# Timing of the probability transposes in the main loop of a fused cross-attention and FFN kernel

A Trainium2 kernel in Tile, reviewed for correctness before it was run.

## The reference

~~~python
import numpy as np
import jax
import jax.numpy as jnp
def _softmax(x, axis=-1):
    return jax.nn.softmax(x, axis=axis)
def _gelu(x):
    return jax.nn.gelu(x, approximate=True)
def _silu(x):
    return jax.nn.silu(x)
def _sigmoid(x):
    return jax.nn.sigmoid(x)
def _layernorm(x, axis=-1, eps=1e-05):
    m = jnp.mean(x, axis=axis, keepdims=True)
    v = jnp.var(x, axis=axis, keepdims=True)
    return (x - m) / jnp.sqrt(v + eps)
def _scatter_add(tgt, idx, src, axis=0):
    return tgt.at[idx].add(src)
def _segment_sum(src, seg, n):
    return jax.ops.segment_sum(src, seg, n)
kernel_name = 'mk_xattn_ffn_d1_seqx_r2_9b4629'
def setup_inputs(seed: int=0):
    np.random.seed(seed)
    _w = jnp.asarray
    def _rec_inputs():
        import jax
        import jax.numpy as jnp
        _rk = jax.random.key(seed)
        x = -0.000125 + 0.9999 * jax.random.normal(jax.random.fold_in(_rk, 1), (8, 1024, 512), jnp.float32)
        _lenS = 1024 - jax.random.randint(jax.random.fold_in(_rk, 7), (8,), 0, max(1, 1024 // 4) + 1, jnp.int32)
        _lenS2 = 64 - jax.random.randint(jax.random.fold_in(_rk, 8), (8,), 0, max(1, 64 // 4) + 1, jnp.int32)
        _ctx_768P = jax.random.normal(jax.random.fold_in(_rk, 11), (8, 16, 384), jnp.float32)
        _ctx_768c = jax.random.dirichlet(jax.random.fold_in(_rk, 511), 0.3 * jnp.ones((16,), jnp.float32), (8, 64))
        _ctx_768t = jnp.einsum('bsk,bkd->bsd', _ctx_768c, _ctx_768P)
        _ctx_768t = _ctx_768t * jax.lax.rsqrt(jnp.mean(jnp.square(_ctx_768t)) + 1e-12) * 0.953939
        ctx_768 = 0.00272024 + 0.999456 * (_ctx_768t + 0.3 * jax.random.normal(jax.random.fold_in(_rk, 611), (8, 64, 384), jnp.float32))
        return (x, ctx_768)
    x, ctx_768 = _rec_inputs()
    def _L0_xattn_setup():
        import jax, jax.numpy as jnp
        import numpy as np
        QUERY_DIM = 512
        CONTEXT_DIM = 384
        HEADS = 8
        DIM_HEAD = 64
        INNER = HEADS * DIM_HEAD
        key = jax.random.key(seed)
        ks = jax.random.split(key, 7)
        B, S, L = (8, 2048, 77)
        x = jax.random.normal(ks[0], (B, S, QUERY_DIM), dtype=jnp.float32)
        context = jax.random.normal(ks[1], (B, L, CONTEXT_DIM), dtype=jnp.float32)
        Wq = jax.random.normal(ks[2], (QUERY_DIM, INNER), dtype=jnp.float32) * QUERY_DIM ** (-0.5)
        Wk = jax.random.normal(ks[3], (CONTEXT_DIM, INNER), dtype=jnp.float32) * CONTEXT_DIM ** (-0.5)
        Wv = jax.random.normal(ks[4], (CONTEXT_DIM, INNER), dtype=jnp.float32) * CONTEXT_DIM ** (-0.5)
        Wo = jax.random.normal(ks[5], (INNER, QUERY_DIM), dtype=jnp.float32) * INNER ** (-0.5)
        bo = jax.random.normal(ks[6], (QUERY_DIM,), dtype=jnp.float32) * 0.01
        return {'x': x, 'context': context, 'Wq': Wq, 'Wk': Wk, 'Wv': Wv, 'Wo': Wo, 'bo': bo}
    _L0_xattn_all = _L0_xattn_setup()
    _L0_xattn_in = {k: v for k, v in _L0_xattn_all.items() if k in ('Wq', 'Wk', 'Wv', 'Wo', 'bo')}
    del _L0_xattn_all
    def _L0_ffn_setup():
        import jax, jax.numpy as jnp
        import numpy as np
        HIDDEN = 512
        INNER = 2048
        def _weight_quant(w):
            scale = 1.0 / jnp.clip(jnp.mean(jnp.abs(w)), 1e-05)
            wq = jnp.clip(jnp.round(w * scale), -1.0, 1.0) / scale
            return w + jax.lax.stop_gradient(wq - w)
        def _act_quant(x):
            scale = 127.0 / jnp.clip(jnp.max(jnp.abs(x), axis=-1, keepdims=True), 1e-05)
            xq = jnp.clip(jnp.round(x * scale), -128.0, 127.0) / scale
            return x + jax.lax.stop_gradient(xq - x)
        def _bitlinear(x, w):
            return jnp.einsum('bsi,oi->bso', _act_quant(x), _weight_quant(w))
        key = jax.random.key(seed)
        k0, k1, k2, k3 = jax.random.split(key, 4)
        x = jax.random.normal(k0, (4, 1024, HIDDEN), dtype=jnp.float32)
        w_gate = jax.random.normal(k1, (INNER, HIDDEN), dtype=jnp.float32) / np.sqrt(HIDDEN)
        w_up = jax.random.normal(k2, (INNER, HIDDEN), dtype=jnp.float32) / np.sqrt(HIDDEN)
        w_down = jax.random.normal(k3, (HIDDEN, INNER), dtype=jnp.float32) / np.sqrt(INNER)
        return {'x': x, 'w_gate': w_gate, 'w_up': w_up, 'w_down': w_down}
    _L0_ffn_all = _L0_ffn_setup()
    _L0_ffn_in = {k: v for k, v in _L0_ffn_all.items() if k in ('w_gate', 'w_up', 'w_down')}
    del _L0_ffn_all
    return {'x': x, 'ctx_768': ctx_768, 'L0_xattn_Wq': _L0_xattn_in['Wq'], 'L0_xattn_Wk': _L0_xattn_in['Wk'], 'L0_xattn_Wv': _L0_xattn_in['Wv'], 'L0_xattn_Wo': _L0_xattn_in['Wo'], 'L0_xattn_bo': _L0_xattn_in['bo'], 'L0_ffn_w_gate': _L0_ffn_in['w_gate'], 'L0_ffn_w_up': _L0_ffn_in['w_up'], 'L0_ffn_w_down': _L0_ffn_in['w_down']}
def reference(x, ctx_768, L0_xattn_Wq, L0_xattn_Wk, L0_xattn_Wv, L0_xattn_Wo, L0_xattn_bo, L0_ffn_w_gate, L0_ffn_w_up, L0_ffn_w_down):
    import jax
    import jax.numpy as jnp
    def _L0_xattn_ref(x, context, Wq, Wk, Wv, Wo, bo):
        import jax, jax.numpy as jnp
        import numpy as np
        QUERY_DIM = 512
        CONTEXT_DIM = 384
        HEADS = 8
        DIM_HEAD = 64
        INNER = HEADS * DIM_HEAD
        B, S, _ = x.shape
        L = context.shape[1]
        scale = DIM_HEAD ** (-0.5)
        q = (x @ Wq).reshape(B, S, HEADS, DIM_HEAD).transpose(0, 2, 1, 3)
        k = (context @ Wk).reshape(B, L, HEADS, DIM_HEAD).transpose(0, 2, 1, 3)
        v = (context @ Wv).reshape(B, L, HEADS, DIM_HEAD).transpose(0, 2, 1, 3)
        attn = jnp.einsum('bhsd,bhld->bhsl', q, k) * scale
        attn = jax.nn.softmax(attn, axis=-1)
        out = jnp.einsum('bhsl,bhld->bhsd', attn, v)
        out = out.transpose(0, 2, 1, 3).reshape(B, S, INNER)
        return out @ Wo + bo
    def _L0_ffn_ref(x, w_gate, w_up, w_down):
        import jax, jax.numpy as jnp
        import numpy as np
        HIDDEN = 512
        INNER = 2048
        def _weight_quant(w):
            scale = 1.0 / jnp.clip(jnp.mean(jnp.abs(w)), 1e-05)
            wq = jnp.clip(jnp.round(w * scale), -1.0, 1.0) / scale
            return w + jax.lax.stop_gradient(wq - w)
        def _act_quant(x):
            scale = 127.0 / jnp.clip(jnp.max(jnp.abs(x), axis=-1, keepdims=True), 1e-05)
            xq = jnp.clip(jnp.round(x * scale), -128.0, 127.0) / scale
            return x + jax.lax.stop_gradient(xq - x)
        def _bitlinear(x, w):
            return jnp.einsum('bsi,oi->bso', _act_quant(x), _weight_quant(w))
        gate = jax.nn.silu(_bitlinear(x, w_gate))
        up = _bitlinear(x, w_up)
        return _bitlinear(gate * up, w_down)
    x = x + _L0_xattn_ref(_layernorm(x, axis=-1), ctx_768, L0_xattn_Wq, L0_xattn_Wk, L0_xattn_Wv, L0_xattn_Wo, L0_xattn_bo)
    x = x + _L0_ffn_ref(_layernorm(x, axis=-1), L0_ffn_w_gate, L0_ffn_w_up, L0_ffn_w_down)
    return x
_drawn_inputs = setup_inputs
def setup_inputs(seed=0):
    import zlib
    import numpy as np
    out = dict(_drawn_inputs(seed))
    spreads = {}
    factors = {'L0_xattn_bo': 5.807}
    for name, (base, spread) in spreads.items():
        noise = np.random.default_rng([zlib.crc32(name.encode()), seed]).standard_normal(out[name].shape)
        drawn = base * np.exp(spread * noise) if base else spread * noise
        out[name] = jnp.asarray(drawn.astype(out[name].dtype))
    for name, factor in factors.items():
        out[name] = (out[name] * factor).astype(out[name].dtype)
    return out
~~~

## The kernel before

This version deadlocked:

~~~text
DeadlockException: Deadlock detected!
Tile p_a9_1344 (needed by I-1390, InstTensorCopy from kernel.py::396) is waiting for a slot of tag 'p' of pool 'apool' (bufs=2); all of that tag's slots are held by p_a7_1199, p_a8_1343.
If the tiles on a line above must be live at the same time, raise bufs= for their tag or give some of them another tag.
  line 970, in kernel: with _tile.TileContext(nc) as tc:
~~~

Parts that the change does not touch are left out, as marked.

~~~python
from contextlib import ExitStack
import concourse.bass as bass
import concourse.tile as tile
from concourse import mybir
from concourse.bass import ts
from concourse.masks import make_identity
from concourse._compat import with_exitstack
F32 = mybir.dt.float32
BF16 = mybir.dt.bfloat16
U16 = mybir.dt.uint16
FP8 = mybir.dt.float8e4
AF = mybir.ActivationFunctionType
ALU = mybir.AluOpType
AX = mybir.AxisListType
PSUM = bass.MemoryType.PSUM
ET = mybir.EngineType
ALL = {ET.PE, ET.Activation, ET.DVE, ET.Pool, ET.SP}
P = 128
HEADS = 8
EPS = 1e-5
CLIP = 1e-5
MAGIC = 12582912.0
# ... lines 23 to 37 left out
):
    nc = tc.nc
    B, S, D = x.shape
    L, C = context.shape[1:]
    FF = w_gate.shape[0]
    ND = D // P
    NC = C // P
    NF = FF // P
    NS = FF // 512
    BL = B * L
    NT = S // P
    NQ = NT // 2
    NU = B * NT
    LEAD = 6
    HALF = FF // 2
    assert D == 512 and L * 2 == P and D == HEADS * 64 and BL == 512
    const = ctx.enter_context(tc.tile_pool(name="const", bufs=1))
    apool = ctx.enter_context(tc.tile_pool(name="apool", bufs=1))
    small = ctx.enter_context(tc.tile_pool(name="small", bufs=4))
    fpool = ctx.enter_context(tc.tile_pool(name="fpool", bufs=2))
    psum = ctx.enter_context(tc.tile_pool(name="psum", bufs=1, space=PSUM))
    ctx.enter_context(tc.manual_schedule(engines=ALL))
    rounds = {"product": [6, 7], "bank": [0, 1, 2, 3, 4], "weights": [5], "x": [6], "z": [7], "y": [7]}
    def next_bank(kind, name):
        n = rounds[kind].pop(0)
        rounds[kind].append(n)
        return psum.tile([P, 512], F32, tag=f"bank_{n}", name=name)
# ... lines 65 to 70 left out
    ident = const.tile([P, P], F32, name="ident")
    make_identity(nc, ident)
    ident_b = const.tile([P, P], BF16, name="ident_b")
    nc.vector.tensor_copy(ident_b, ident)
    magic = const.tile([P, 1], F32, name="magic")
    nc.vector.memset(magic, MAGIC)
    minus_magic = const.tile([P, 1], F32, name="minus_magic")
    nc.vector.memset(minus_magic, -MAGIC)
    neg_half = const.tile([P, 3], F32, name="neg_half")
    nc.gpsimd.memset(neg_half, -0.5)
    wq_t = const.tile([P, ND, D], F32, name="wq_t")
    wo_sb = const.tile([P, ND, D], F32, name="wo_sb")
    bo_sb = const.tile([P, D], F32, name="bo_sb")
    k_t = const.tile([P, ND, BL], F32, name="k_t")
    v_t = const.tile([P, ND, BL], F32, name="v_t")
    wg_t = const.tile([P, NF, ND // 2, P], U16, name="wg_t")
    arena = const.tile([P, 2 * ND * FF], BF16, name="arena")
# ... lines 88 to 94 left out
    )
    def every_other(pairs, e):
        return pairs.bitcast(FP8).rearrange("p (m e) -> p e m", e=2)[:, e]
    def in_chunks(whole):
        return whole.rearrange("q (c p e) -> q c e p", p=P, e=2)
    def as_chunks(row):
        return row.rearrange("q (c e p) -> q c e p", p=P, e=2)
    score_rooms = [const.tile([P, ND, 512], F32, name=f"score_w_{i}") for i in range(3)]
    value_rooms = [const.tile([P, ND, D], F32, name=f"value_w_{i}") for i in range(3)]
    x_room = const.tile([P, 12 * D], F32, name="x_room")
    ones = x_room[:, 10 * D :][:, :P]
    nc.vector.memset(ones, 1.0)
    ln_room = const.tile([P, 4 * D], F32, name="ln_room")
    room = const.tile([P, 6 * D * 2], F32, name="room")
# ... lines 109 to 114 left out
    LATE = NU - 10
# ... lines 116 to 118 left out
    w_step = const.tile([P, 3], F32, name="w_step")
    w_scale = const.tile([P, 3], F32, name="w_scale")
# ... lines 121 to 141 left out
    def transpose_context(c):
        held["context", c] = pt = transposed(f"ctx_tp_{c}")
        for k in range(NC):
            n, d = (0, k) if c == NC else (1 + k, c)
            nc.tensor.transpose(pt[:, k, :], ctx_sb[:, n, ts(d, P)], ident)
    def copy_context(c, copy):
        frm = held["context", c][:, :NC, :]
        if c == NC:
            copy(ctx_t[:, :, : 2 * L], frm)
        else:
            copy(ctx_t[:, c, 2 * L :], frm.rearrange("p n m -> p (n m)"))
    early_cols, late_cols = slice(0, 2 * L), slice(2 * L, BL)
    def project_context(w_sb, j, cols, name):
        new = product if (name, j) in (("k_late", 0), ("k_late", 3)) else bank
        pm = new(f"{name}_{j}")[:, : cols.stop - cols.start]
        for c in range(NC):
# ... lines 158 to 162 left out
    def keep_busy(n):
        pm = product("busy")
        for _ in range(n):
            nc.tensor.matmul(pm[:, :P], lhsT=ones, rhs=ones, start=True, stop=True)
    def copy_projected(to, j, cols, name, copy):
        copy(to[:, j, cols], held[name, j])
    def transpose_wq(j):
        held["wq", j] = pt = transposed(f"wq_tp_{j}")
        for n in range(ND):
            nc.tensor.transpose(pt[:, n, :], wq_sb[:, n, ts(j, P)], ident)
    def centre_wq(j):
        row = held["wq", j].rearrange("p n m -> p (n m)")
        st = small.tile([P, 6], F32, tag="st", name=f"st_wq_{j}")
        nc.vector.bn_stats(st, row)
        mv = small.tile([P, 2], F32, tag="mv", name=f"mv_wq_{j}", bufs=8)
# ... lines 178 to 181 left out
    def score_products(two, c):
# ... lines 183 to 192 left out
        held["score", c] = pm
    def score_copies(two, c, h, copy):
        frm = held["score", c][h].rearrange("p (j b l) -> p b j l", j=ND, b=2)
        for b in range(2):
            to = score_w[2 * two + b][:, c, :].rearrange("p (j h l) -> p h j l", j=ND, h=2)
            copy(to[:, h], frm[:, b])
    def value_products(two, j):
        for b in (2 * two, 2 * two + 1):
# ... lines 201 to 208 left out
        held["value", j] = pm
    def value_copies(two, j, h, copy):
        for b in range(2):
            to = value_w[2 * two + b][64 * h : 64 * h + 64, j, :]
            frm = held["value", j][h][64 * b : 64 * b + 64, :]
            if j == 0 and h == 0:
                nc.vector.tensor_tensor(to, frm, bo_sb[64 * b : 64 * b + 64, :], ALU.add)
            else:
                copy(to, frm)
    def mean_var(src, name, to=None):
        st = small.tile([P, 6], F32, tag="st", name=f"st_{name}")
        nc.vector.bn_stats(st, src)
        if to is None:
            to = small.tile([P, 2], F32, tag="mv", name=f"mv_{name}", bufs=8)
        nc.vector.bn_aggr(to, st)
        return to
    def inverse_std(var, name):
        n = var.shape[1]
        ve = small.tile([P, n], F32, tag=f"ve_{n}", name=f"ve_{name}")
        nc.gpsimd.tensor_scalar(ve, var, EPS, 1.0, ALU.add, ALU.mult)
        rs = small.tile([P, n], F32, tag=f"rs_{n}", name=f"rs_{name}", bufs=8)
        nc.gpsimd.tensor_tensor(rs, ve, neg_half[:, :n], ALU.pow)
        return rs
    def norm_stats(*tiles):
        tiles = [t for t in tiles if t]
        n = len(tiles)
        mv = small.tile([P, n, 2], F32, tag=f"mv_{n}", name=f"mv_{tiles[0].name}", bufs=8)
        for i, t in enumerate(tiles):
            t.x = x_tile(t.i)
            t.mv = mean_var(t.x, t.name, mv[:, i, :])
        rs = inverse_std(mv[:, :, 1], tiles[0].name)
        for i, t in enumerate(tiles):
            t.rs = rs[:, i : i + 1]
    def act_scale(am, steps, name, dq=None):
        step = small.tile([P, 1], F32, tag="step", name=f"step_{name}")
        nc.vector.tensor_scalar(step, am, CLIP, 1.0 / 127.0, ALU.max, ALU.mult)
        scale = small.tile([P, 1], F32, tag="scale", name=f"scale_{name}")
        nc.vector.reciprocal(scale, step)
        if dq is None:
            dq = small.tile([P, 2], F32, tag="dq", name=f"dq_{name}")
        n = steps.shape[1]
        nc.vector.tensor_scalar(dq[:, :n], steps, step, None, ALU.mult)
        return scale, dq
    def turn_chunks(to, chunks, name, copy):
        n = len(chunks)
        pt = bank(f"turn_tp_{name}").bitcast(BF16)[:, : n * P].rearrange("p (n m) -> p n m", n=n)
        for c, chunk in enumerate(chunks):
            nc.tensor.transpose(pt[:, c, :], chunk, ident_b)
        copy(to, pt)
    later = []
    def turn_now():
# ... lines 260 to 262 left out
    class Attention:
# ... lines 264 to 270 left out
        def copy_x(self):
            self.x_t = apool.tile([P, ND, P], F32, tag="x_t", name=f"x_t_{self.name}", bufs=2)
            nc.scalar.copy(self.x_t, self.pt)
        def split_x(self):
            pass
        def join_x(self):
            self.transpose_x()
            self.copy_x()
        def split_p(self, room=None):
            pass
        def join_p(self, copy=None):
            self.transpose_p()
            self.copy_p()
# ... lines 284 to 291 left out
        def new_p(self):
            self.p = apool.tile([P, HEADS, L], F32, tag="p", name=f"p_{self.name}", bufs=2)
        def less_maximum(self, scores=None):
            if scores is None:
                scores = self.pm.rearrange("p (h l) -> p h l", h=HEADS)
                self.new_p()
            pm = scores
            mx = small.tile([P, HEADS], F32, tag="mx", name=f"mx_{self.name}")
# ... lines 300 to 305 left out
        def sums(self):
            sm = small.tile([P, HEADS], F32, tag="sm", name=f"sm_{self.name}")
            nc.vector.tensor_reduce(sm, self.p, AX.X, ALU.add)
            self.rc = small.tile([P, HEADS], F32, tag="rc", name=f"rc_{self.name}")
            nc.vector.reciprocal(self.rc, sm)
        def probabilities(self):
            rc = self.rc.unsqueeze(2).to_broadcast([P, HEADS, L])
            nc.gpsimd.tensor_tensor(self.p, self.p, rc, ALU.mult)
        def transpose_p(self):
            self.pt = transposed(f"p_tp_{self.name}")
# ... lines 316 to 318 left out
        def copy_p(self):
            self.p_t = apool.tile([P, ND, P], F32, tag="p_t", name=f"p_t_{self.name}", bufs=2)
            nc.scalar.copy(self.p_t, self.pt)
        def output(self, chunks):
            if chunks[0] == 0:
# ... lines 324 to 333 left out
    def weight_sums(w, sums, which=(1, 3, 2, 4)):
        w11, w12, w21, w22 = (block(w, i, j) for i in range(2) for j in range(2))
        for n in which:
# ... lines 337 to 339 left out
            }[n]
            nc.gpsimd.tensor_tensor(to, plus, less, ALU.subtract)
    class Seven:
        def __init__(self, name, lefts, w, sums):
# ... lines 344 to 346 left out
        def add(self):
            p11, p12, p21, p22 = (self.left(t, i) for t in range(2) for i in range(2))
            s1, s2, s3, s4 = block_sums
            nc.gpsimd.tensor_tensor(s1, p21, p22, ALU.add)
            nc.gpsimd.tensor_tensor(s2, s1, p11, ALU.subtract)
            nc.gpsimd.tensor_tensor(s3, p11, p21, ALU.subtract)
            nc.gpsimd.tensor_tensor(s4, p12, s2, ALU.subtract)
        def product(self, which):
            s1, s2, s3, s4 = block_sums
# ... lines 356 to 367 left out
            for c in range(2):
                nc.tensor.matmul(
                    pm, lhsT=p[:, c, :], rhs=w[:, c, :], start=first and c == 0,
                    stop=c == 1, skip_group_check=not first,
                )
            return pm
    class Pair:
        def __init__(self, i):
            self.tiles = att[2 * i], att[2 * i + 1]
            self.b, self.name = self.tiles[0].b, f"pair{i}"
        def start_scores(self):
            lefts = [t.x_t for t in self.tiles]
            self.seven = Seven(f"s_{self.name}", lefts, score_w[self.b], score_sums)
        def start_output(self):
            lefts = [t.p_t for t in self.tiles]
            self.seven = Seven(f"o_{self.name}", lefts, value_w[self.b], value_sums)
        places = {
# ... lines 385 to 387 left out
        def scores(self, which):
            pm = self.seven.product(which)
            if which == "y":
                for t in self.tiles:
                    t.new_p()
            t, n = self.places[which]
            to = self.tiles[t].p.rearrange("p h l -> p (h l)")[:, ts(n, 2 * P)]
            if which in ("y", "x2", "z1", "x4"):
                return lambda: nc.scalar.copy(to, pm)
            return lambda: nc.vector.tensor_tensor(to, to, pm, ALU.add)
        def output(self, which):
            pm = self.seven.product(which)
            t, n = self.places[which]
            to = self.tiles[t].x[:, ts(n, 2 * P)]
            return lambda: nc.vector.tensor_tensor(to, to, pm, ALU.add)
    class FeedForward:
# ... lines 404 to 411 left out
        def scale_x(self):
            am = small.tile([P, 1], F32, tag="am", name=f"am_x_{self.name}")
            nc.vector.tensor_reduce(am, self.ln, AX.X, ALU.max, apply_absolute_value=True)
            late = late_dq[:, ts(self.i % 8, 2)] if self.i >= LATE else None
            self.scale, self.dq = act_scale(am, w_step[:, 0:2], f"x_{self.name}", late)
        def quantise_x(self):
# ... lines 418 to 422 left out
        def shrink_x(self):
            self.xq = fpool.tile([P, D], BF16, tag="xq", name=f"xq_{self.name}", bufs=1)
            nc.gpsimd.tensor_scalar(
                as_chunks(self.xq), in_chunks(self.ln), -MAGIC, 1.0, ALU.add, ALU.mult
            )
        def turn_x(self):
            if self.i >= LATE:
                self.xq_t = late_xq_t[:, ts(self.i % 8, ND), :]
            else:
                self.xq_t = fpool.tile([P, ND, P], BF16, tag="xq_t", name=f"xq_t_{self.name}")
            chunks = [self.xq[:, ts(c, P)] for c in range(ND)]
            to = self.xq_t
            later.append(lambda: turn_chunks(to, chunks, f"xq_{self.name}", nc.scalar.copy))
        def gate_up(self, s):
            if s == 0:
                self.h, self.ps = [], {}
                n = 4 if self.last else 2
                self.am = small.tile([P, n], F32, tag="am_h", name=f"am_h_{self.name}")
            if s % 2 == 0:
# ... lines 442 to 475 left out
        def scale_h(self):
            am = small.tile([P, 1], F32, tag="am", name=f"am_{self.name}")
            nc.vector.tensor_reduce(am, self.am, AX.X, ALU.max)
            self.scale, self.dq = act_scale(am, w_step[:, 2:3], f"h_{self.name}")
        def quantise_h(self, i):
            self.hq_t = hq_t_rooms[self.i % 2]
            h, hq = self.h[i], hq_rooms[i]
            nc.scalar.activation(h, h, AF.Identity, bias=magic, scale=self.scale)
            nc.gpsimd.tensor_scalar(as_chunks(hq), in_chunks(h), -MAGIC, 1.0, ALU.add, ALU.mult)
            chunks = [hq[:, ts(f, P)] for f in range(NF // 2)]
            to, copy = self.hq_t[:, ts(i, NF // 2), :], (nc.scalar.copy, nc.vector.tensor_copy)[i]
            later.append(lambda: turn_chunks(to, chunks, f"hq_{self.name}_{i}", copy))
        def output(self):
            pm = product(f"down_{self.name}")
# ... lines 490 to 502 left out
        def quantise_h_last(self):
# ... lines 504 to 513 left out
            for q in range(2):
                nc.gpsimd.tensor_scalar(
                    as_chunks(hq_rooms[0][:, ts(q, 512)]), in_chunks(h[:, ts(q, 512)]),
                    -MAGIC, 1.0, ALU.add, ALU.mult,
                )
            for i in (1, 0):
                turn_chunks(
                    self.hq_t[:, ts(i, NF // 2), :],
                    [hq_rooms[i][:, ts(f, P)] for f in range(NF // 2)], f"hq_{self.name}_{i}",
                    (nc.scalar.copy, nc.vector.tensor_copy)[i],
                )
        def output_last(self):
# ... lines 526 to 548 left out
    def load_chunk(n):
# ... lines 550 to 552 left out
        if i < 2:
# ... lines 554 to 556 left out
            )
        else:
            nc.sync.dma_start(out=t, in_=w[ts(c, P), :])
        chunks[i, c] = t
    sums = [small.tile([P, 4], F32, tag=f"wsum_{i}", name=f"wsum_{i}", bufs=1) for i in range(3)]
    unused = arena[:, 6 * NC * D :][:, :2048]
    def chunk_sum(n, on_scalar):
        i, c = divmod(n, 4)
        t, to = chunks[i, c], sums[i][:, c : c + 1]
        if on_scalar:
            nc.scalar.activation(unused, t, AF.Abs, accum_out=to)
        else:
            nc.vector.tensor_reduce(to, t, AX.X, ALU.add, apply_absolute_value=True)
    def weight_total(i):
        held["total", i] = small.tile([P, 1], F32, tag="wtot", name=f"wtot_{i}")
# ... lines 572 to 583 left out
    def round_half(n, where):
        scale = w_scale[:, n // 8 : n // 8 + 1]
        rounded_by[n] = where
        if where == "a":
            nc.scalar.activation(part(n), part(n), AF.Identity, bias=magic, scale=scale)
        else:
            engine = nc.vector if where == "v" else nc.gpsimd
            engine.tensor_scalar(part(n), part(n), scale, MAGIC, ALU.mult, ALU.add)
    def shrink_half(n):
        tag = ("x2", "p2", "x2_t", "p2_t")[n % 4]
        held["half", n] = wq = apool.tile([P, 2 * D], BF16, tag=tag, name=f"wq_{n}")
        if rounded_by[n] == "a":
            nc.gpsimd.tensor_scalar(wq, part(n), -MAGIC, 1.0, ALU.add, ALU.mult)
        else:
            nc.scalar.activation(wq, part(n), AF.Sign, bias=minus_magic)
    def clip_half(n):
        pass
    def turn_half(n):
# ... lines 602 to 605 left out
        if i < 2:
# ... lines 607 to 614 left out
            pt = pt.rearrange("p r k e f -> p (r k) e f")
        else:
            src = wq.rearrange("q (k p e) -> q k e p", k=4, e=2)
            pt = pt.rearrange("p (k e d) -> p k e d", k=4, e=2)
            for k in range(4):
                for e in range(2):
                    nc.tensor.transpose(pt[:, k, e, :], src[:, k, e, :], ident_b)
            to = w_t.rearrange("p f d -> p (f d)").bitcast(FP8)
            to = to.rearrange("p (f d e) -> p f d e", f=NF // 2, e=2)
            to = to[:, ts(g, 4), ts(c, P), :]
        for e in range(2):
            nc.vector.tensor_scalar(
                to[:, :, :, e], pt[:, :, e, :], -1.0, 1.0, ALU.max, ALU.min, saturate=False
            )
    att = [Attention(i) for i in range(NU)]
    ffn = [FeedForward(i) for i in range(NU)]
    both = list(range(ND // 2)), list(range(ND // 2, ND))
    every = list(range(ND))
    rows = context.rearrange("b l c -> (b l) c").rearrange("(n p) c -> p n c", p=P)
    first_loads = [
        (ctx_sb[:, :1, :], rows[:, :1, :]),
        (wk_sb, w_k.rearrange("(n p) d -> p n d", p=P)),
        (wq_sb, w_q.rearrange("(n p) d -> p n d", p=P)),
        (wv_sb, w_v.rearrange("(n p) d -> p n d", p=P)),
        (wo_sb, w_o.rearrange("(n p) d -> p n d", p=P)),
        (bo_sb, b_o.unsqueeze(0).partition_broadcast(P).rearrange("p o d -> p (o d)")),
        (ctx_sb[:, 1:, :], rows[:, 1:, :]),
    ]
    copies = {"a": nc.scalar.copy, "v": nc.vector.tensor_copy}
    def ffn_stats(part):
        f = ffn[0]
        if part == "a":
            f.x = x_tile(0)
            f.mv = mean_var(f.x, f.name)
        elif part == "b":
            f.rs = inverse_std(f.mv[:, 1:2], f.name)
        elif part == "c":
            f.normalise()
            f.scale_x()
        else:
            {"d": f.round_x, "e": f.shrink_x, "f": f.turn_x}[part]()
    def keep(table, i, value):
        table[i] = value
    means = {}
    kinds = {
        "load": lambda n: nc.sync.dma_start(out=first_loads[n][0], in_=first_loads[n][1]),
        "load_x": load_x,
        "busy": keep_busy,
        "chunk": load_chunk,
        "context": transpose_context,
        "copy_context": lambda c, e: copy_context(c, copies[e]),
        "wq": transpose_wq,
        "centre_wq": centre_wq,
        "k": lambda j: project_context(wk_sb, j, early_cols, "k"),
        "copy_k": lambda j, e: copy_projected(k_t, j, early_cols, "k", copies[e]),
        "v": lambda j: project_context(wv_sb, j, early_cols, "v"),
        "copy_v": lambda j, e: copy_projected(v_t, j, early_cols, "v", copies[e]),
        "k_late": lambda j: project_context(wk_sb, j, late_cols, "k_late"),
        "copy_k_late": lambda j, e: copy_projected(k_t, j, late_cols, "k_late", copies[e]),
        "v_late": lambda j: project_context(wv_sb, j, late_cols, "v_late"),
        "copy_v_late": lambda j, e: copy_projected(v_t, j, late_cols, "v_late", copies[e]),
        "score": lambda c: score_products(0, c),
        "score_copies": lambda c, e: score_copies(0, c, "va".index(e), copies[e]),
        "value": lambda j: value_products(0, j),
        "value_copies": lambda j, e: value_copies(0, j, "va".index(e), copies[e]),
        "mean_var": lambda i: keep(means, i, mean_var(x_tile(i), f"a{i}")),
        "inverse_std": lambda i: setattr(att[i], "rs", inverse_std(means[i][:, 1:2], f"a{i}")),
        "transpose_x": lambda i: att[i].transpose_x(),
        "copy_x": lambda i: att[i].copy_x(),
        "scores": lambda i: att[i].scores(every),
        "maximum": lambda i: att[i].less_maximum(),
        "exp": lambda i: att[i].exponentials(),
        "sums": lambda i: att[i].sums(),
        "probabilities": lambda i: att[i].probabilities(),
        "transpose_p": lambda i: att[i].transpose_p(),
        "copy_p": lambda i: att[i].copy_p(),
        "attend": lambda i: att[i].output(every),
        "residual": lambda i: att[i].residual(),
        "sum": lambda n, e: chunk_sum(n, e == "a"),
        "total": weight_total,
        "spread": spread_total,
        "scale": weight_scale,
        "round": round_half,
        "shrink": shrink_half,
        "clip": clip_half,
        "turn": turn_half,
        "ffn": ffn_stats,
    }
    order = """
        load.0 load.1 load.2 load.6 load_x.0 load.3 chunk.0 chunk.1 chunk.2 chunk.3 busy.7 context.3
        load.4 load.5 copy_context.3.v load_x.1 chunk.4 busy.8 k.2 k.0 copy_k.2.v k.1 copy_k.0.a k.3
        copy_k.1.v wq.1 copy_k.3.v wq.2 centre_wq.1 wq.3 context.1 context.2 copy_context.1.a
        context.0 centre_wq.2 copy_context.2.a transpose_x.0 copy_context.0.a copy_x.0
        k_late.0 centre_wq.3 wq.0 chunk.5 chunk.6 chunk.7 mean_var.0 load_x.2 v.1 centre_wq.0 v.0 copy_k_late.0.v
        inverse_std.0 copy_v.1.a v.3 sum.0.a v_late.1 copy_v.3.v mean_var.1 copy_v.0.v
        inverse_std.1 score.3 copy_v_late.1.v sum.1.v score.1 score_copies.3.a score_copies.1.a
        score_copies.3.v sum.2.a score_copies.1.v score.0
        sum.3.a score.2 score_copies.0.v k_late.3 score_copies.2.v score_copies.2.a total.0
        score_copies.0.a spread.0 v_late.2 copy_k_late.3.a scale.0 round.0.v round.5.a
        round.6.g value.3 mean_var.3 round.4.g shrink.0 round.2.v v_late.3 inverse_std.3
        value_copies.3.a turn.0 value_copies.3.v round.3.a value.0 mean_var.2 sum.4.a scores.0
        value_copies.0.v inverse_std.2 copy_v_late.2.v sum.5.a round.1.v copy_v_late.3.v
        transpose_x.1 maximum.0 sum.6.a v.2 k_late.1 copy_v.2.a sum.7.v exp.0 v_late.0
        copy_x.1 value_copies.0.a scores.1 sums.0 shrink.1 total.1 copy_v_late.0.v
        probabilities.0 mean_var.5 shrink.2 turn.1 copy_k_late.1.v inverse_std.5 round.7.a
        mean_var.4 turn.2 transpose_p.0 transpose_x.2 shrink.3 maximum.1 value.2 copy_p.0
        chunk.8 copy_x.2 inverse_std.4 chunk.9 spread.1 value.1 clip.3 shrink.4 scale.1 turn.3
        scores.2 value_copies.2.a value_copies.1.v round.13.g turn.4 exp.1 shrink.5
        value_copies.2.v value_copies.1.a round.9.g clip.5 shrink.6 transpose_x.3 sums.1
        round.14.g turn.5 attend.0 copy_x.3 maximum.2 probabilities.1 round.12.a turn.6
        round.8.g sum.9.v exp.2 shrink.7 round.15.a scores.3 round.10.g shrink.8 clip.7
        chunk.10 sums.2 round.11.g turn.7 shrink.9 residual.0 probabilities.2 transpose_p.1
        ffn.a shrink.10 chunk.11 transpose_x.4 k_late.2 maximum.3 copy_p.1 copy_x.4 sum.10.v
        exp.3 attend.1 turn.9 shrink.11 turn.8 copy_k_late.2.a sums.3 turn.11 sum.8.v sum.11.a
        probabilities.3 transpose_p.2 turn.10 scores.4 shrink.12 copy_p.2 total.2 residual.1
        shrink.13 clip.12 turn.12 transpose_x.5 maximum.4 shrink.14 spread.2 turn.13 copy_x.5
        scale.2 shrink.15 attend.2 round.21.a round.17.v turn.14 round.16.g clip.15 exp.4
        load_x.3 round.20.g round.22.v turn.15 shrink.16 sums.4 round.18.g transpose_p.3
        turn.16 shrink.17 residual.2 scores.5 ffn.b copy_p.3 round.19.g turn.17
        shrink.18 probabilities.4 ffn.c turn.18 shrink.19 attend.3 round.23.g
        shrink.20 turn.19 maximum.5 mean_var.6 inverse_std.6 ffn.d turn.20 shrink.21 transpose_p.4 copy_p.4 exp.5
        residual.3 ffn.e transpose_x.6 clip.21 ffn.f copy_x.6 sums.5 attend.4 shrink.22 turn.21
        probabilities.5 shrink.23 turn.22 turn.23 residual.4
    """
    for entry in order.split():
        kind, n, *on = entry.split(".")
        kinds[kind](int(n) if n.isdigit() else n, *on)
    rounds["bank"].append(5)
    load_x(4)
    weight_sums(score_w[1], score_sums)
    weight_sums(value_w[0], value_sums, (1, 2))
    def quantised(k):
        if k < NU - 11:
            return [k + 1]
        late = {11: [10, 9], 10: [8], 9: [7], 8: [6, 5], 6: [4, 3], 5: [2], 4: [1]}
        return [NU - i for i in late.get(NU - k, [])]
    def downs(k):
        late = NU - 7
        if k < late:
            return [k - 1] if k > 0 else []
        return {late: [], NU - 1: [NU - 3, NU - 2], NU: [NU - 1]}.get(k, [k - 2])
    pairs = [Pair(i) for i in range(NU // 2)]
    FIRST = NT // 2
    for k in range(NU + 1):
        f = ffn[k] if k < NU else None
        quant, extra = ([ffn[i] for i in quantised(k)] + [None, None])[:2]
        alone = att[k + LEAD] if k < 2 else None
        even = k % 2 == 0
        after = att[k + LEAD + 2] if k + LEAD + 2 < NU else None
        scored = pairs[(k + LEAD) // 2] if even and FIRST <= (k + LEAD) // 2 < NU // 2 else None
        soft = pairs[(k + LEAD - 1) // 2] if not even and FIRST <= (k + LEAD - 1) // 2 < NU // 2 else None
        joined = pairs[(k + LEAD - 2) // 2] if even and FIRST <= (k + LEAD - 2) // 2 < NU // 2 else None
        done = pairs[(k + 3) // 2] if not even and 3 <= k < NU - 6 else None
        if k == NU - 6:
            done = pairs[-1]
        if k == 0:
            prev = att[LEAD - 1]
            prev.transpose_p()
            prev.copy_p()
            att[LEAD + 1].transpose_x()
            norm_stats(att[LEAD + 1], quant, after)
        elif (k == 1 or even and k != 2 or k > NU - 6) and k != NU - 6 and quant:
            norm_stats(quant, extra, after)
        b, at = divmod(k + LEAD + 2, NT)
        rounding = [0, 1] if k > 0 and f else []
        def round_next(n):
            for i in rounding[:n]:
                ffn[k - 1].quantise_h(i)
            del rounding[:n]
        last = NU - 6 <= k < NU - 1
        if not last and k != 2 and not (soft and k > NU - 10):
            round_next(1 if scored or soft else 2)
        if after and even and k != 2:
            after.split_x()
        def part(which):
            if scored:
                return scored.scores(which)
            return done.output(which) if done else lambda: None
        if k == 0:
            nc.scalar.preload_act_table(AF.Exp)
            alone.scores(every)
            alone.less_maximum()
            alone.exponentials()
            att[LEAD + 1].copy_x()
            nc.scalar.preload_act_table(AF.Silu)
            quant.normalise()
            alone.sums()
            alone.probabilities()
            alone.split_p()
            quant.scale_x()
        if k == 1:
            alone.scores(every)
            rounds["product"] = rounds["bank"]
            alone.less_maximum()
            quant.normalise()
            quant.scale_x()
        if k == 0:
            prev.output(both[0])
        if k == NU - 6:
            f.gate_up(0)
            f.gate_up(1)
        part("y")()
        if scored:
            round_next(1)
        part("x1")()
        if soft:
            soft.tiles[0].sums()
            soft.tiles[0].probabilities()
            soft.tiles[0].split_p()
        if (k == 2 or not even and 1 < k < NU - 6) and (quant or after):
            norm_stats(quant, extra, after)
        if k == 2:
            after.split_x()
        early = quant and not soft and k < NU - 6
        if f:
            if k != NU - 6:
                f.gate_up(0)
            f.gated(0)
            f.largest(0)
        if early and k > 1:
            quant.normalise()
            quant.scale_x()
        if f:
            if not last:
                round_next(2)
        if k == 0:
            prev.output(both[1])
            prev.residual()
        part("z1")()
        part("x2")()
        if early and k < 2:
            quant.quantise_x()
            weight_sums(value_w[0], value_sums, ((4,), (3,))[k])
        if soft:
            soft.tiles[1].sums()
            soft.tiles[1].probabilities()
        if at == 4 and b < B:
            weight_sums(value_w[b], value_sums)
        if f:
            if k != NU - 6:
                f.gate_up(1)
            f.gated(1)
            round_next(2)
        if early and k > 1:
            quant.quantise_x()
        part("x3")()
        part("z2")()
        if after and not even:
            after.join_x()
        if quant and not early:
            quant.normalise()
            quant.scale_x()
        if scored:
            t = scored.tiles[0]
            t.less_maximum(t.p)
        if f:
            f.largest(1)
        if extra:
            extra.normalise()
        if not even and 5 + k // 2 < NU // 2:
            load_x(5 + k // 2)
        if f:
            f.gate_up(2)
            f.intermediate(2)
        part("x4")()
        if after and even:
            after.join_x()
        if scored:
            t = scored.tiles[1]
            t.less_maximum(t.p)
        if extra:
            extra.scale_x()
        if f:
            f.gate_up(3)
            f.gated(3)
        if k in (0, 2):
            att[LEAD + k // 2].join_p(nc.gpsimd.tensor_copy)
        if joined and k < NU - 6:
            joined.tiles[1].join_p(nc.gpsimd.tensor_copy)
        if quant and not early:
            quant.quantise_x()
        if soft:
            soft.tiles[0].join_p(nc.scalar.copy)
            soft.tiles[1].split_p("px"[k == NU - 7])
            if k == NU - 7:
                soft.tiles[1].join_p(nc.gpsimd.tensor_copy)
        if even and 2 <= k < NU - 6 or k == NU - 7:
            following = pairs[(k + 5) // 2]
            following.start_output()
            following.seven.add()
        elif not even and k < NU - 8:
            following = pairs[(k + LEAD + 1) // 2]
            following.start_scores()
            following.seven.add()
        if extra:
            extra.quantise_x()
        if k == NU - 7:
            norm_stats(ffn[k + 3], ffn[k + 4])
        ready = list(scored.tiles) if scored else [att[LEAD + 1]] if k == 1 else []
        if ready:
            nc.scalar.preload_act_table(AF.Exp)
            for t in ready:
                t.exponentials()
            nc.scalar.preload_act_table(AF.Silu)
        if f:
            f.largest(3)
        if k == 1:
            alone.sums()
            alone.probabilities()
            alone.split_p()
        if after and even:
            att[after.i + 1].split_x()
        if at == 0 and 0 < k and b < B:
            weight_sums(score_w[b], score_sums)
        if f:
            f.scale_h()
            if f.last:
                f.quantise_h_last()
        if k + LEAD < NU:
            two, at = divmod(k + LEAD, 2 * NT)
            if two + 1 < B // 2:
                if 8 <= at < 12:
                    score_products(two + 1, at - 8)
                    for h in range(2):
                        score_copies(two + 1, at - 8, h, nc.scalar.copy)
                elif 12 <= at:
                    value_products(two + 1, at - 12)
                    for h in range(2):
                        value_copies(two + 1, at - 12, h, nc.scalar.copy)
        turn_now()
        for i in downs(k):
            if i == NU - 1:
                ffn[i].output_last()
            else:
                ffn[i].output()
_INS = [
    "x", "ctx_768", "L0_xattn_Wq", "L0_xattn_Wk", "L0_xattn_Wv", "L0_xattn_Wo", "L0_xattn_bo",
    "L0_ffn_w_gate", "L0_ffn_w_up", "L0_ffn_w_down",
]
_OUTS = [((8, 1024, 512), "float32")]
def kernel(**inputs):
    import numpy as _np
    import concourse.bacc as _bacc
    import concourse.tile as _tile
    from concourse import mybir as _mybir
    from concourse.bass_utils import run_bass_kernel_spmd as _run
    nc = _bacc.Bacc("TRN2", target_bir_lowering=False, num_devices=1)
    arrays, args = {}, []
    for name in _INS:
        a = _np.ascontiguousarray(inputs[name])
        arrays[f"in_{name}_dram"] = a
        args.append(nc.dram_tensor(f"in_{name}_dram", a.shape, _mybir.dt.from_np(a.dtype), kind="ExternalInput").ap())
    for i, (shape, dtype) in enumerate(_OUTS):
        dt = _mybir.dt.from_np(_np.dtype(dtype))
        args.append(nc.dram_tensor(f"out_{i}_dram", shape, dt, kind="ExternalOutput").ap())
    with _tile.TileContext(nc) as tc:
        xattn_ffn_kernel(tc, *args)
    r = _run(nc, [arrays], core_ids=[0])
    got = tuple(r.results[0][f"out_{i}_dram"] for i in range(len(_OUTS)))
    return got[0]
~~~

## The change

The kernel runs attention several tiles ahead of the feed-forward part, with every engine held to the written order, and keeps the softmax probabilities in two fp32 slots of tag `p`. The change transposes and copies both tiles of a pair into `p_t` in the same odd trip that normalises them, instead of leaving the second tile for the next even trip. The two tiles handled alone, 6 and 7, are transposed in trips 0 and 1. Both `p` slots are then free before the next pair's score products are written.

~~~diff
--- before.py
+++ after.py
@@ -762,9 +762,8 @@
         even = k % 2 == 0
         after = att[k + LEAD + 2] if k + LEAD + 2 < NU else None
         scored = pairs[(k + LEAD) // 2] if even and FIRST <= (k + LEAD) // 2 < NU // 2 else None
         soft = pairs[(k + LEAD - 1) // 2] if not even and FIRST <= (k + LEAD - 1) // 2 < NU // 2 else None
-        joined = pairs[(k + LEAD - 2) // 2] if even and FIRST <= (k + LEAD - 2) // 2 < NU // 2 else None
         done = pairs[(k + 3) // 2] if not even and 3 <= k < NU - 6 else None
         if k == NU - 6:
             done = pairs[-1]
         if k == 0:
@@ -886,19 +885,15 @@
             extra.scale_x()
         if f:
             f.gate_up(3)
             f.gated(3)
-        if k in (0, 2):
-            att[LEAD + k // 2].join_p(nc.gpsimd.tensor_copy)
-        if joined and k < NU - 6:
-            joined.tiles[1].join_p(nc.gpsimd.tensor_copy)
+        if k == 0:
+            alone.join_p()
         if quant and not early:
             quant.quantise_x()
         if soft:
-            soft.tiles[0].join_p(nc.scalar.copy)
-            soft.tiles[1].split_p("px"[k == NU - 7])
-            if k == NU - 7:
-                soft.tiles[1].join_p(nc.gpsimd.tensor_copy)
+            for t in soft.tiles:
+                t.join_p()
         if even and 2 <= k < NU - 6 or k == NU - 7:
             following = pairs[(k + 5) // 2]
             following.start_output()
             following.seven.add()
@@ -920,9 +915,9 @@
             f.largest(3)
         if k == 1:
             alone.sums()
             alone.probabilities()
-            alone.split_p()
+            alone.join_p()
         if after and even:
             att[after.i + 1].split_x()
         if at == 0 and 0 < k and b < B:
             weight_sums(score_w[b], score_sums)
~~~

## The check

The check is the build for the chip, then a run in the instruction-level simulator with its race detector on. The run must end, and the outputs must be finite and agree with the reference within bounds. The ways it can end:

A. it passes
B. a data race: two accesses to the same memory (SBUF, PSUM or DRAM) that nothing orders, a PSUM bank conflict among them
C. a semaphore race: a wait that different increments can meet, or an increment or clear that is not ordered with a wait and can change what the wait sees
D. deadlock or hang: instructions wait on each other for ever, whether the build finds the cycle, the simulator stops, or the run times out
E. NaN or inf turns up in an output or on the way
F. wrong values: finite, but they differ from the reference by more than the check allows
G. a read of memory that was never written or still holds another tile's data, or an access out of bounds
H. the build refuses the kernel: no space, an operand or instruction that the hardware rules do not allow, or a check of the builder such as low-precision accumulation
I. the chip stops the program with an error

## The review, before the run

Engines follow code order, so data dependencies point forward. The main risk is a slot whose holder is released only by later code. Here NU = 64, LEAD = 6, FIRST = 4.

**Tag `p`, bufs=2.** The reported stall was at k=2: `scored` is pair 4, `new_p` makes p_a8 and p_a9, and p_a7 was transposed only after `gated(3)` of that trip.
- p_a6 is now transposed at k=0 (`if k == 0: alone.join_p()`), after `alone.probabilities()`.
- p_a7 is created at k=1, when a5 (transposed at the start of k=0) has left. It is transposed in the `if k == 1` block, after `exponentials`, `sums` and `probabilities`.
- At k=2 both slots are free on PE before `part("y")`.
- Pair n is scored at k=2n-6 and is `soft` at k=2n-5, where both tiles are joined. Pair n+1 writes at k=2n-4. This holds for pairs 4 to 31 (k=2 to 57).

**Tag `p_t`, bufs=2.** The earlier join makes these slots the new place to check.
- p_t_a5 is last read by `prev.output(both[1])` at k=0. p_t_a6 takes a4's slot at k=0, and p_t_a7 takes a5's at k=1.
- Pair 3 is added at the end of k=2 and multiplied at k=3 (`done = pairs[(k + 3) // 2]`). Its last product, `part("x4")`, precedes the joins of tiles 8 and 9.
- In every odd trip from 3 to 57, `done` holds pair (k+3)//2 and `soft` holds the next pair, with the joins after x4.
- At k=57 pair 30 finishes, tiles 62 and 63 are joined, and `pairs[31].start_output()` follows. k=58 multiplies them.

**Tag `x_t`, bufs=2.** Tile 8 is copied after a6's scores in k=0, and tile 9 after a7's scores in k=1. From k=2, the even tile is joined after `part("x4")` and the odd one in the next trip. `start_scores` finds both.

**`block_sums`.** Score sums are written at the end of odd trips and output sums at the end of even trips, plus k=57. Each follows the seven products that read the previous set.

**PSUM.** From k=1 products and transposes rotate over six banks, while the seven products keep 6 and 7. Each new transpose is copied at once by `copy_p`. The joins follow `gated(3)`, so a second transpose there adds little pressure even if a gate bank lived until `largest(3)`. The Trainium skill's PSUM page warns of collisions in a shared bank; these banks are Tile tiles, so their accesses are ordered.

**Tag `xq`, bufs=1.** At k=53, 56 and 58, `extra.quantise_x()` may have to wait for the turn of `quant`'s `xq` in `turn_now()`. PE reaches that turn without needing Pool work queued behind the wait, because the joins and `seven.add()` come earlier. It is a stall, not a cycle.

**Names and calls.** `joined` has no remaining use. `join_p` ignores its copy argument and always uses `nc.scalar.copy`, so dropping the argument changes nothing. `split_p` is a no-op.

**x rooms and weight rooms.** No load, residual or weight sum moves. Tiles 12 and 13 load at k=3, after outputs 0 and 1. Score and value rooms rotate by three, with their last readers earlier.

**Numerics.** The arithmetic is unchanged, with fp32 transposes and products throughout the attention part. Each transpose still reads `p` after the Pool multiply, and every `p_t` is complete before `seven.add()`.

**Space.** No tile is added. SBUF is tight by rough count, but the earlier build got as far as scheduling.

**Least trusted place.** Code after k=2 was never scheduled in the fp32 form, particularly the tail from k=53 to 58. `Seven.product` and the gate code are partly unseen. No cycle was found there.

Chances: A 0.78, B 0.02, C 0.01, D 0.07, E 0.01, F 0.05, G 0.01, H 0.04, I 0.01.

Forecast: A

## The result

The version read memory that it had not written, or went out of bounds.

~~~text
RuntimeError: Attempt to read data for sbuf tensor xq_t_f0_971 (id: 135) accessed memory that's uninitialized
~~~

## The repair

A later version passed the same check. Against the failing version:

~~~diff
--- before.py
+++ after.py
@@ -647,18 +647,19 @@
             f.x = x_tile(0)
             f.mv = mean_var(f.x, f.name)
         elif part == "b":
             f.rs = inverse_std(f.mv[:, 1:2], f.name)
         elif part == "c":
             f.normalise()
             f.scale_x()
         else:
             {"d": f.round_x, "e": f.shrink_x, "f": f.turn_x}[part]()
+            turn_now()
     def keep(table, i, value):
         table[i] = value
     means = {}
     kinds = {
         "load": lambda n: nc.sync.dma_start(out=first_loads[n][0], in_=first_loads[n][1]),
         "load_x": load_x,
         "busy": keep_busy,
         "chunk": load_chunk,
         "context": transpose_context,
@@ -869,29 +870,31 @@
         if f:
             f.largest(1)
         if extra:
             extra.normalise()
         if not even and 5 + k // 2 < NU // 2:
             load_x(5 + k // 2)
         if f:
             f.gate_up(2)
             f.intermediate(2)
+        turn_now()
         part("x4")()
         if after and even:
             after.join_x()
         if scored:
             t = scored.tiles[1]
             t.less_maximum(t.p)
         if extra:
             extra.scale_x()
         if f:
             f.gate_up(3)
             f.gated(3)
+        turn_now()
         if k == 0:
             alone.join_p()
         if quant and not early:
             quant.quantise_x()
         if soft:
             for t in soft.tiles:
                 t.join_p()
         if even and 2 <= k < NU - 6 or k == NU - 7:
             following = pairs[(k + 5) // 2]
@@ -930,24 +933,24 @@
             if two + 1 < B // 2:
                 if 8 <= at < 12:
                     score_products(two + 1, at - 8)
                     for h in range(2):
                         score_copies(two + 1, at - 8, h, nc.scalar.copy)
                 elif 12 <= at:
                     value_products(two + 1, at - 12)
                     for h in range(2):
                         value_copies(two + 1, at - 12, h, nc.scalar.copy)
-        turn_now()
         for i in downs(k):
             if i == NU - 1:
                 ffn[i].output_last()
             else:
                 ffn[i].output()
+        turn_now()
 _INS = [
     "x", "ctx_768", "L0_xattn_Wq", "L0_xattn_Wk", "L0_xattn_Wv", "L0_xattn_Wo", "L0_xattn_bo",
     "L0_ffn_w_gate", "L0_ffn_w_up", "L0_ffn_w_down",
 ]
 _OUTS = [((8, 1024, 512), "float32")]
 def kernel(**inputs):
     import numpy as _np
     import concourse.bacc as _bacc
     import concourse.tile as _tile
~~~

## Which parts matter

Each of these was run through the same check:

- the repair without its part at lines 878 to 878 (from `part("x4")()`) of the failing version: passed the check
- the repair without its part at lines 889 to 889 (from `if k == 0:`) of the failing version: passed the check
- the repair without its part at lines 939 to 939 (from `turn_now()`) of the failing version: passed the check
- only the part of the repair at lines 656 to 656 (from `def keep(table, i, value):`) of the failing version: gave wrong values ("output 0 (8, 1024, 512): relative error 2.543e-02 (under 2e-2 is asked for); farthest at (7, 534, 336): 1.449661135673523 for 0.15906047821044922")
- only the part of the repair at lines 939 to 939 (from `turn_now()`) of the failing version: was refused by the build ("  line 964, in kernel: with _tile.TileContext(nc) as tc:")
- the repair without its part at lines 945 to 945 (from `_INS = [`) of the failing version: read memory that it had not written, or went out of bounds ("RuntimeError: Attempt to read data for sbuf tensor xq_t_f4_1679 (id: 225) accessed memory that's potentially conflicting with /   - xq_t_f2_1228 (line 432, id: 179)")

## Why

The fault is a read of `xq_t` that comes before its write in program order. It lies in lines the change never touched.

`turn_x` does not transpose anything when called. It makes the tile `xq_t` and queues the work: `later.append(lambda: turn_chunks(to, chunks, f"xq_{self.name}", nc.scalar.copy))`. `turn_now()`, whose body is left out above, is what runs the queue. For ffn[0] the queueing happens in the opening `order`, at the entry `ffn.f`. Neither `ffn_stats` nor the loop over `order` drains the queue. The one visible call is near the end of each trip of the main loop.

Trip k=0 then reaches `f.gate_up(0)` with f = ffn[0], well before that call. The gate products read `xq_t_f0`, which nothing has written. All engines are held to code order, so the later write cannot move ahead, and Tile sees only a read followed by a write. Hence "sbuf tensor xq_t_f0_971 ... accessed memory that's uninitialized". Other tiles escape: ffn[k+1] and the late ones are quantised in an earlier trip, whose end drains the queue.

The `turn_now()` after `{"d": f.round_x, "e": f.shrink_x, "f": f.turn_x}[part]()` removes this. Alone it gets past the message, so it is a cure for the read. It is not enough: that run gave wrong values, relative error 2.543e-02.

The second fault fits trip k=63. `quantise_h` for ffn[62] writes `hq_rooms` and queues its transposes. In the same trip `quantise_h_last` for ffn[63] writes `hq_rooms[0]` again and transposes it directly. Only then does the end-of-trip `turn_now()` run, so ffn[62]'s queued transposes read ffn[63]'s bytes. Everything is ordered, so no race is reported.

Either new mid-trip call, before `part("x4")()` or after `f.gated(3)`, drains ffn[62] before `quantise_h_last`. The repair passes without either one. No run leaves out both while keeping the rest.

Moving the end-of-trip call behind `downs(k)` seems not to be needed: the repair with the old call kept beside the new one also passed, and nothing printed queues work between the two. One call at the end of the trip is needed, though. Without both, the run failed on `xq_t_f4_1679` against `xq_t_f2_1228`. At k=3 `soft` is set, so `early` is false and ffn[4] is quantised after both mid-trip calls. Its turn would come in k=4, behind its own `gate_up(0)`. With bufs=2 its slot is f2's. Removing the old call alone leaves no drain in the printed code and the build refused it; the reason is not printed.

The smallest repair this supports is the call in `ffn_stats` plus one mid-trip call, with the old end call left alone (not run). The `p` and `p_t` joins have nothing to do with the failure: the build got through and the repair keeps them.

The evidence does not prove the k=63 account. The farthest element, row 534, belongs to tile 6 of batch 7 (ffn[62]) if rows are dealt as 8p + tile, since 534 = 66·8 + 6. With rows in blocks of 128 it belongs to tile 4. The printed code does not fix which.

## On a chip

The read would do harm on a chip too: TensorE would multiply whatever bytes lay in that slot, so the first FFN tile would be wrong, probably with no error. The overwrite of `hq_rooms`, if it is as described, is plain program order and would give wrong values there as well. Both rest on the code; nothing shown states what unwritten SBUF holds on a chip.

## The review in hindsight

The review gave G a chance of 0.01 and forecast a pass. It came within a step of the fault in its `xq` paragraph: "may have to wait for the turn of `quant`'s `xq` in `turn_now()`". It knew that the transposes were deferred, but followed only the release of the source slot. It never asked whether the destination `xq_t` was written before its first reader.

Its closing remark, "Code after k=2 was never scheduled in the fp32 form", is true of scheduling, but code that was scheduled had still not been run. The earlier version died of a deadlock at build, so nothing of it had been simulated and no read in the opening or in trip 0 had been checked.

Three printed lines would have shown it: `later.append(...)` in `turn_x`, the entry `ffn.f` in `order`, and the single printed `turn_now()` call standing far below `f.gate_up(0)`.

The review also passed over `hq_rooms`, which `quantise_h_last` rewrites while queued transposes that read them may still be waiting. "The arithmetic is unchanged" was true of the diff, but said nothing of code that had never run. Its slot counts for `p`, `p_t` and `x_t` led to no wrong conclusion: the build went through.

## What to carry to other kernels

Where work is queued in a list and run later, find every place that drains the queue, and check that each first reader of a destination comes after the drain that runs its job. Count the warm-up code and the last trip separately from the steady loop. Check also that nothing rewrites a queued job's source before the drain, since Tile orders the accesses as written and no race is raised. A version that stopped with a deadlock at build has had none of its data checked, so unchanged lines deserve the same trace as the diff.
